# Two macaron layers: feed-forward, softmax attention, retention and gated row lookup

A Trainium2 kernel in raw Bass, and a series of changes to it. Each change is traced through the code, then its result is given.

The kernel keeps eight batches of 256 tokens in `x` and runs the ten stages of `SCHEDULE` over them. Each engine has its own program in one block; `pipeline` runs a stage as nine steps, with steps 1 to 6 in a three-trip `Fori` whose body holds two steps. In attention, PE computes scores into banks 0 and 1 so that DVE can take the maxima, recomputes them transposed into banks 2 to 5 for ACT's `Exp`, and multiplies by the values into bank 6. ACT copies bank 6 to `oT`, and PE turns `oT` through bank 7 for the division on DVE. Only explicit semaphore counts order the engines, and `wait` adds one for the semaphores that SP raises at the start.

## The inputs

The reference program's inputs, by name, type and shape:

~~~text
L0_attn_x: float32 [8, 256, 256]
L0_attn_w_qkv: float32 [256, 768]
L0_attn_w_proj: float32 [256, 256]
L0_ffn_w1: float32 [1024, 256]
L0_ffn_b1: float32 [1024]
L0_ffn_w2: float32 [256, 1024]
L0_ffn_b2: float32 [256]
L1_attn_w_qkv: float32 [256, 768]
L1_attn_w_g: float32 [256, 256]
L1_attn_w_proj: float32 [256, 256]
L1_attn_gn_weight: float32 [256]
L1_attn_gn_bias: float32 [256]
L1_ffn_gate_w: float32 [626, 256]
L1_ffn_gate_b: float32 [626]
L1_ffn_vector_pool: float32 [625, 33, 256]
~~~

## The kernel

This version passes the check below. Parts that the changes do not touch are left out, as marked.

~~~python
from contextlib import ExitStack
import concourse.bass as bass
import numpy as np
from concourse import mybir
P = 128
NB, T, D = 8, 256, 256
H, HD = 16, 16
F = 1024
NV, NL, LAYER = 625, 33, 16
KT = D // P
TT = T // P
FT = F // P
NS = NV + 1
NSH = NS // 2
LN_EPS = 1e-5
QUANT_EPS = 1e-8
PAIRS = H // 2
QUADS = H // 4
STEPS = NB + 1
F32 = mybir.dt.float32
F16 = mybir.dt.float16
BF16 = mybir.dt.bfloat16
U32 = mybir.dt.uint32
I32 = mybir.dt.int32
ALU = mybir.AluOpType
ACT = mybir.ActivationFunctionType
AX = mybir.AxisListType
RMAX = bass.bass_isa.ReduceOp.max
RADD = bass.bass_isa.ReduceOp.add
XN_SCALE = 1024.0
GELU_SCALE = 2.0 ** 14
QK_SCALE = (32.0, 0.5)
EXPONENT_BITS = 0x7F800000
SCHEDULE = [("ffn", 0), ("project", 0), ("attend", 0), ("output", 0), ("ffn", 1),
            ("gate", 0), ("project", 1), ("retain", 1), ("output", 1), ("gate", 1)]
NORM_OF = {("ffn", 0): 0, ("project", 0): 1, ("ffn", 1): 2, ("gate", 0): 3, ("project", 1): 4, ("gate", 1): 5}
UPDATE_OF = {("ffn", 0): 0, ("output", 0): 1, ("ffn", 1): 2, ("gate", 0): 3, ("output", 1): 4, ("gate", 1): 5}
# ... lines 38 to 75 left out
def macaron_kernel(nc, a, out, schedule=SCHEDULE):
    ctx = ExitStack()
    with ctx:
        def sb(name, shape, dt=F32):
            return ctx.enter_context(nc.sbuf_tensor(name, shape, dt))
        def sem(name):
            return ctx.enter_context(nc.semaphore(name))
# ... lines 83 to 171 left out
        def sc(i):
            return small[:, i:i + 1]
        H_SCALE, Y_SCALE, S_SCALE = 0, 1, (2, 3)
        ps = ctx.enter_context(nc.psum_tensor("ps", [P, 8, 512], F32))
        def bank(i, *shape):
            v = ps[:, i, :]
            if not shape:
                return v
            names = "abcd"[:len(shape)]
            return v.rearrange(f"p ({' '.join(names)}) -> p {' '.join(names)}",
                               **{c: s for c, s in zip(names, shape)})
        tr_bank = bank(0, KT, T)
        in_first, in_rest, in_ident, in_const, in_w1, in_w2, in_small, in_att, in_att1, in_gate, in_gatew, in_gn = (
            sem(n) for n in ("in_first", "in_rest", "in_ident", "in_const", "in_w1", "in_w2", "in_small", "in_att",
                             "in_att1", "in_gate", "in_gatew", "in_gn"))
        setup_dve, setup_pool, abs_summed, spread = (sem(n) for n in ("setup_dve", "setup_pool", "abs_summed", "spread"))
        constants_set, w1_quantized, w2_quantized, zeroed, att_scaled, gate_bias_set = (
            sem(n) for n in ("constants_set", "w1_quantized", "w2_quantized", "zeroed", "att_scaled", "gate_bias_set"))
        maxed = sem("maxed")
        x_ready, norm_step, var_ready, rstd_ready, xn_ready, turned, xT_ready = (
            sem(n) for n in ("x_ready", "norm_step", "var_ready", "rstd_ready", "xn_ready", "turned", "xT_ready"))
        xl_ready, h_done, gelu_done, hh_done, hl_done, y_done, bias_added = (
            sem(n) for n in ("xl_ready", "h_done", "gelu_done", "hh_done", "hl_done", "y_done", "bias_added"))
        projected, multiplied, roped, rh_ready, rl_ready, picked, stacked_act, stacked_dve = (
            sem(n) for n in ("projected", "multiplied", "roped", "rh_ready", "rl_ready", "picked",
                             "stacked_act", "stacked_dve"))
        vg_done, vg_kept = sem("vg_done"), sem("vg_kept")
        s_done, max_done, m_step, m_ready, m_turned, mT_ready, st_done, exp_done = (
            sem(n) for n in ("s_done", "max_done", "m_step", "m_ready", "m_turned", "mT_ready", "st_done", "exp_done"))
        vaug_ready, pv_done, o_kept, o_turned, recip_done, normed = (
            sem(n) for n in ("vaug_ready", "pv_done", "o_kept", "o_turned", "recip_done", "normed"))
        rs_done, masked, copied, centre_step, centred, gvar_ready, grstd_ready, gate_step, gated = (
            sem(n) for n in ("rs_done", "masked", "copied", "centre_step", "centred", "gvar_ready",
                             "grstd_ready", "gate_step", "gated"))
        out_copied, out_turned, oT_ready, out_done = (sem(n) for n in ("out_copied", "out_turned", "oT_ready", "out_done"))
        sc_done, sc_kept, top_step, index_ready, keep_ready, keep_step, keep_added = (
            sem(n) for n in ("sc_done", "sc_kept", "top_step", "index_ready", "keep_ready", "keep_step", "keep_added"))
        gathered = [sem("gathered0"), sem("gathered1")]
        stored = sem("stored")
        from_one = (o_turned, y_done, keep_added, x_ready, picked, normed, hl_done, hh_done, gated, centred)
        def wait(eng, s, value):
            if not (isinstance(value, int) and value <= 0):
                eng.wait_ge(s, value + (1 if s in from_one else 0))
        def wait_apart(eng, s, value):
            wait(eng, s, value)
            eng.nop(nofuse=True)
        def pipeline(eng, step):
            step(0, 0, 0)
            with eng.Fori(0, NB // 2 - 1) as i:
                step(i * 2 + 1, 1, i)
                step(i * 2 + 2, 0, i + 1)
            step(NB - 1, 1, NB // 2 - 1)
            step(NB, 0, NB // 2)
        def pipeline_by_two(eng, step):
# ... lines 226 to 229 left out
            for b in range(NB - 3, NB + 1):
                step(b, b % 2, b // 2)
        def following(b):
            return not isinstance(b, int) or b + 1 < NB
        def present(b):
            return not isinstance(b, int) or b < NB
        def preceding(b):
            return not isinstance(b, int) or b >= 1
        def tiles(b):
            return bass.ds(b * TT, TT)
        def tile(b, j):
            return bass.ds(b * TT + j, 1)
        def flat(ap):
            return ap
        block = ctx.enter_context(nc.Block())
        @block.sync
        def _(sp):
            for s in from_one:
                sp.sem_inc(s, 1)
            x_d = a["L0_attn_x"].rearrange("b (j p) d -> p (b j) d", p=P)
            sp.dma_start(ident[:], a["c_ident"]).then_inc(in_ident, 16)
            sp.dma_start(x[:, 0:TT, :], x_d[:, 0:TT, :]).then_inc(in_first, 16)
            sp.dma_start(w1raw, a["w1T"].rearrange("(k p) n -> p k n", p=P)).then_inc(in_w1, 16)
            sp.dma_start(b1s[:], a["b1P"]).then_inc(in_small, 16)
            sp.dma_start(w2raw, a["w2T"].rearrange("(k p) n -> p k n", p=P)).then_inc(in_w2, 16)
            sp.dma_start(b2h[:], a["L0_ffn_b2"].partition_broadcast(P)).then_inc(in_small, 16)
            sp.dma_start(x[:, TT:, :], x_d[:, TT:, :]).then_inc(in_rest, 16)
            for dst, name in ((picks[:].bitcast(F16), "c_pick"),
                              (minus.rearrange("p a b -> p (a b)"), "c_minus"),
                              (three[:], "c_three")):
                sp.dma_start(dst, a[name]).then_inc(in_const, 16)
            def attention_weights(r):
                if r == 1:
                    wait(sp, x_ready, 2 * NB)
                s = (in_att, in_att1)[r]
                sp.dma_start(wqkv[:], a[f"L{r}_attn_w_qkv"].rearrange("(k p) n -> p k n", p=P)).then_inc(s, 16)
                sp.dma_start(wproj[:], a[f"L{r}_attn_w_proj"].rearrange("(k p) n -> p k n", p=P)).then_inc(s, 16)
                for which in range(2):
                    sp.dma_start(tables[:, which], a["c_tables"][r, which]).then_inc(s, 16)
            attention_weights(0)
            sp.dma_start(gbraw, a["L1_ffn_gate_b"].partition_broadcast(P)).then_inc(in_gate, 16)
            sp.dma_start(wg[:], a["L1_attn_w_g"].rearrange("(k p) n -> p k n", p=P)).then_inc(in_gate, 16)
            gatew_d = a["gatewT"].rearrange("(k p) n -> p k n", p=P)
            if ("gate", 0) in schedule:
                attention_weights(1)
                sp.dma_start(gatew[0], gatew_d).then_inc(in_gatew, 16)
            if ("retain", 1) in schedule:
                wait(sp, picked, 2 * 8 * NB)
                sp.dma_start(gnw, a["L1_attn_gn_weight"].partition_broadcast(P)).then_inc(in_gn, 16)
                sp.dma_start(gnb, a["L1_attn_gn_bias"].partition_broadcast(P)).then_inc(in_gn, 16)
                sp.dma_start(causal, a["c_causal"]).then_inc(in_gn, 16)
            if ("gate", 1) in schedule:
                wait(sp, gated, TT * NB)
                sp.dma_start(gatew[1], gatew_d).then_inc(in_gatew, 16)
            last = UPDATE_OF[schedule[-1]]
            out_d = out.rearrange("b (j p) d -> p (b j) d", p=P)
            with sp.Fori(0, NB) as b:
                wait(sp, x_ready, b + (last * NB + 1))
                sp.dma_start(out_d[:, tiles(b), :], x[:, tiles(b), :]).then_inc(stored, 16)
            sp.wait_ge(stored, 16 * NB)
        @block.tensor
        def _(pe):
            def turn(n, p):
                wait(pe, xn_ready, n + 1)
                wait(pe, xT_ready, n)
                for k in range(KT):
                    for j in range(TT):
                        m = nc.tensor.transpose(tr_bank[:, k, j * P:(j + 1) * P], xn[:, p, j, k * P:(k + 1) * P], ident[:])
                m.then_inc(turned, 1)
            def ffn(r):
                l, u = NORM_OF["ffn", r], UPDATE_OF["ffn", r]
# ... lines 301 to 328 left out
                def step(b, p, h):
                    if present(b):
                        up(b, p)
                    if following(b):
                        turn(b + (l * NB + 1), 1 - p)
                    if preceding(b):
                        down(b - 1, 1 - p)
                pipeline(pe, step)
            def project(r):
# ... lines 338 to 343 left out
                def heads(b, p):
                    n = b + r * NB
                    wait(pe, xT_ready, b + (l * NB + 1))
                    for i, (w, c0) in enumerate(((wqkv, 0), (wrot, 0), (wqkv, D), (wrot, D))):
# ... lines 348 to 352 left out
                        m.then_inc(projected, 1)
                def tokens(w, c0, m0, p):
                    wait(pe, vg_kept, m0)
                    for j in range(TT):
# ... lines 357 to 374 left out
                def step(b, p, h):
                    if present(b):
                        heads(b, p)
                    if following(b):
                        turn(b + (l * NB + 1), 1 - p)
                    if preceding(b):
                        stacks(b - 1, 1 - p)
                    if present(b):
                        if r == 0:
                            tokens(wqkv, 2 * D, b, p)
                        else:
                            tokens(wqkv, 2 * D, b * 2 + NB, p)
                            tokens(wg, 0, b * 2 + (NB + 1), p)
                pipeline(pe, step)
            def stacks_done(r):
                pe.wait_ge(stacked_act, 8 * NB * (r + 1) + 2)
                pe.wait_ge(stacked_dve, 4 * NB * (r + 1) + 2)
            def turn_heads(b, p, r, tile_of=range(TT)):
                n = b + r * NB
                wait(pe, o_kept, n * QUADS + QUADS)
                for j in tile_of:
                    if r == 0:
                        if j == 0:
                            wait(pe, mT_ready, b + 2 if following(b) else NB)
                        wait(pe, normed, b * 2 + j)
                    else:
                        wait(pe, centred, b * 2 + j)
                    for q in range(QUADS):
                        m = nc.tensor.transpose(bank(7)[:, q * P:(q + 1) * P], oT[:, p, q, j * P:(j + 1) * P], ident[:])
                    m.then_inc(o_turned, 1)
            def values(b, p, q, r):
                n = b + r * NB
                wait(pe, vaug_ready, n + 1)
                wait(pe, o_kept, n * QUADS + q)
                for j in range(TT):
                    if r == 0:
                        wait(pe, exp_done, b * 8 + (2 * q + j + 1))
                    for g in range(4):
                        h = 4 * q + g
                        cols = slice(0, T) if r == 0 or j == 0 else slice(P, T)
                        rhs = probs[:, q % 2, j, g, 0:(T if r == 0 or j == 0 else P)]
                        m = nc.tensor.matmul(bank(6)[32 * g:32 * g + 32, cols], vaug[:, p, j, h, :], rhs,
                                             start=(j == 0), stop=(j == TT - 1), tile_position=(0, 32 * g))
                m.then_inc(pv_done, 1)
            def attend():
                copies = [0]
                def own(b):
                    if isinstance(b, int):
                        return b
                    copies[0] += 1
                    register = pe.alloc_register(f"batch_{copies[0]}")
                    pe.reg_mov(register, b)
                    return pe.snap(register, donate=True, min_val=1, max_val=NB - 1)
                def first_scores(b, s):
                    j, pair = s // PAIRS, s % PAIRS
                    wait(pe, max_done, b * 16 + (s - 1))
                    for e in range(2):
                        m = nc.tensor.matmul(bank(s % 2, 2, T)[:, e, :], qstack[:, bass.ds(b, 1), pair, j * P:(j + 1) * P],
                                             kstack[:, bass.ds(b, 1), pair, e, :], start=True, stop=True)
                    m.then_inc(s_done, 1)
                def turn_max(b, p):
                    wait(pe, m_ready, b + 1)
                    wait(pe, mT_ready, b)
                    wait_apart(pe, normed, b * 2 - 2)
                    for j in range(TT):
                        m = nc.tensor.transpose(bank(7)[0:3 * H, :].bitcast(BF16)[:, j * P:(j + 1) * P],
                                                mparts[:, p, j, :, :].rearrange("q a h -> q (a h)"), identb[:])
                    m.then_inc(m_turned, 1)
                def scores_T(b, p, q, j, half):
                    if q == 0 and j == 0 and half == 0:
                        wait(pe, mT_ready, b + 1)
                    if half == 0:
                        wait(pe, exp_done, b * 8 + (2 * q + j - 1))
                    for g in (2 * half, 2 * half + 1):
                        pair, e = (4 * q + g) // 2, g % 2
                        dst = bank(2 + 2 * j + g // 2, 2, T)[:, g % 2, :]
                        nc.tensor.matmul(dst, kstack[:, bass.ds(b, 1), pair, e, j * P:(j + 1) * P],
                                         qstack[:, bass.ds(b, 1), pair, :], start=True, stop=False)
                        m = nc.tensor.matmul(dst, minus[:, 4 * q + g, :], mT[:, p, :], start=False, stop=True)
                    if half == 1:
                        m.then_inc(st_done, 1)
                stacks_done(0)
                for s in range(2 * PAIRS):
                    first_scores(0, s)
                turn_max(0, 0)
                def step(b, p, h):
                    ahead = iter(range(2 * PAIRS))
                    def first():
                        s = next(ahead, None)
                        if s is not None and following(b):
                            first_scores(own(b + 1), s)
                    def unit(u):
                        mine = own(b)
                        for half in range(2):
                            scores_T(mine, p, u // 2, u % 2, half)
                            first()
                    if present(b):
                        unit(0)
                    if preceding(b):
                        values(b - 1, 1 - p, 3, 0)
                    if present(b):
                        first()
                        unit(1)
                        unit(2)
                    if preceding(b):
                        turn_heads(b - 1, 1 - p, 0, (0,))
                    if present(b):
                        first()
                        values(b, p, 0, 0)
                        first()
                        unit(3)
                        unit(4)
                    if preceding(b):
                        turn_heads(b - 1, 1 - p, 0, (1,))
                    if present(b):
                        values(b, p, 1, 0)
                        first()
                        unit(5)
                        unit(6)
                        values(b, p, 2, 0)
                        if following(b):
                            turn_max(b + 1, 1 - p)
                        unit(7)
                pipeline(pe, step)
            def retain():
                def scores_T(b, p, q):
                    for i, (kj, tj) in enumerate(((0, 0), (0, 1), (1, 1))):
                        if i == 0:
                            wait(pe, masked, b * 8 + (2 * q - 2))
                            wait(pe, copied, b * 4 + (q - 1))
                        for g in range(4):
                            pair, e = (4 * q + g) // 2, g % 2
                            m = nc.tensor.matmul(bank(3 * (q % 2) + i, 4, P)[:, g, :],
                                                 kstack[:, bass.ds(b, 1), pair, e, kj * P:(kj + 1) * P],
                                                 qstack[:, bass.ds(b, 1), pair, tj * P:(tj + 1) * P], start=True, stop=True)
                        m.then_inc(rs_done, 1)
                def weigh(b, p, q):
                    wait(pe, masked, b * 8 + (2 * q + 2))
                    wait(pe, copied, b * 4 + (q + 1))
                    values(b, p, q, 1)
                stacks_done(1)
                def step(b, p, h):
                    if present(b):
                        scores_T(b, p, 0)
                        scores_T(b, p, 1)
                        weigh(b, p, 0)
                    if preceding(b):
                        turn_heads(b - 1, 1 - p, 1)
                    if present(b):
                        scores_T(b, p, 2)
                        weigh(b, p, 1)
                        scores_T(b, p, 3)
                        weigh(b, p, 2)
                        weigh(b, p, 3)
# ... lines 529 to 540 left out
                def step(b, p, h):
                    if following(b):
                        turn_out(b + 1, 1 - p)
                    if present(b):
                        wait(pe, oT_ready, b + (r * NB + 1))
                        wait(pe, x_ready, b + (u * NB - 1))
                        for j in range(TT):
                            for k in range(KT):
                                m = nc.tensor.matmul(bank(1 + p, TT, D)[:, j, :], xT[:, p, k, j * P:(j + 1) * P],
                                                     wproj[:, k, :], start=(k == 0), stop=(k == KT - 1))
                        m.then_inc(out_done, 1)
# ... lines 552 to 558 left out
                def step(b, p, h):
                    if present(b):
                        n = b + r * NB
                        wait(pe, xT_ready, b + (l * NB + 1))
                        for j in range(TT):
                            wait(pe, sc_kept, n * 2 + (j - 1))
                            for half in range(2):
                                dst = bank(1 + 2 * j + half)[:, 0:NSH]
                                cols = slice(half * NSH, (half + 1) * NSH)
                                for k in range(KT):
                                    nc.tensor.matmul(dst, xT[:, p, k, j * P:(j + 1) * P], gatew[r][:, k, cols],
                                                     start=(k == 0), stop=False)
                                m = nc.tensor.matmul(dst, three[:], gateb[:, cols], start=False, stop=True)
                            m.then_inc(sc_done, 1)
                            if j == 0 and following(b):
                                turn(b + (l * NB + 1), 1 - p)
# ... lines 575 to 590 left out
        def _(act):
            copy = nc.scalar.activation
            def keep_turned(n, p):
                wait(act, turned, n + 1)
                nc.scalar.activation(xT[:, p], tr_bank, ACT.Copy).then_inc(xT_ready, 1)
            def ffn(r):
                l = NORM_OF["ffn", r]
                def parts(b, p):
                    wait(act, turned, b + (l * NB + 1))
                    nc.scalar.activation(xh[:, p], tr_bank, ACT.Copy, scale=XN_SCALE).then_inc(xT_ready, 1)
                def gelu(b, p):
                    n = b + r * NB
# ... lines 603 to 612 left out
                def step(b, p, h):
                    if present(b):
                        gelu(b, p)
                    if following(b):
                        parts(b + 1, 1 - p)
                pipeline(act, step)
            def project(r):
# ... lines 620 to 622 left out
                def high(b, p):
                    n = b + r * NB
                    wait(act, roped, n + 1)
                    wait(act, picked, n * 8 - 8)
                    nc.scalar.activation(rh[:, p], turn1, ACT.Copy).then_inc(rh_ready, 1)
                def stacks(b):
                    n = b + r * NB
                    for s in range(8):
# ... lines 631 to 634 left out
                        else:
                            m = nc.scalar.activation(kstack[0:64, bass.ds(b, 1), pair:pair + 2, 0, :],
                                                     bank(6 + s % 2, 2, T)[0:64], ACT.Copy)
                        m.then_inc(stacked_act, 1)
                def keep(dst, func, b, m0):
                    wait(act, vg_done, m0 + 1)
                    nc.scalar.activation(dst[:, tiles(b), :], bank(5, TT, D), func).then_inc(vg_kept, 1)
                keep_turned(l * NB, 0)
                def step(b, p, h):
                    if following(b):
                        keep_turned(b + (l * NB + 1), 1 - p)
                    if preceding(b):
                        stacks(b - 1)
                    if present(b):
                        high(b, p)
                        if r == 0:
                            keep(vout, ACT.Copy, b, b)
                        else:
                            keep(vout, ACT.Copy, b, b * 2 + NB)
                            keep(silug, ACT.Silu, b, b * 2 + (NB + 1))
                pipeline(act, step)
            def keep_heads(b, p, q, r):
                n = b + r * NB
                wait(act, pv_done, n * QUADS + (q + 1))
                if q == 0:
                    wait(act, o_turned, n * 2 - 2)
                if r == 0:
                    m = nc.scalar.activation(oT[:, p, q, :], bank(6)[:, 0:T], ACT.Copy)
                else:
                    m = nc.scalar.activation(oT[:, p, q, :], bank(6)[:, 0:T], ACT.Copy, scale=sc(S_SCALE[1]))
                m.then_inc(o_kept, 1)
            def attend():
                def keep_max(b, p):
                    wait(act, m_turned, b + 1)
                    nc.scalar.activation(mT[0:3 * H, p, :], bank(7)[0:3 * H, :].bitcast(BF16)[:, 0:T], ACT.Copy).then_inc(mT_ready, 1)
                def exps(b, q, tile_of=range(TT)):
                    for j in tile_of:
                        wait(act, st_done, b * 8 + (2 * q + j + 1))
                        wait(act, pv_done, b * QUADS + (q - 1))
                        nc.scalar.activation(probs[:, q % 2, j], ps[:, 2 + 2 * j:4 + 2 * j, :].rearrange("p a (b n) -> p (a b) n", b=2),
                                             ACT.Exp, scale=sc(S_SCALE[0])).then_inc(exp_done, 1)
                keep_max(0, 0)
                def step(b, p, h):
                    if present(b):
                        exps(b, 0)
                    if preceding(b):
                        keep_heads(b - 1, 1 - p, 3, 0)
                    if present(b):
                        exps(b, 1)
                        keep_heads(b, p, 0, 0)
                        exps(b, 2)
                        keep_heads(b, p, 1, 0)
                        exps(b, 3, (0,))
                        keep_heads(b, p, 2, 0)
                    if following(b):
                        keep_max(b + 1, 1 - p)
                    if present(b):
                        exps(b, 3, (1,))
                pipeline(act, step)
            def retain():
                def past(b, q):
                    wait(act, rs_done, b * 12 + (3 * q + 2))
                    wait(act, pv_done, b * QUADS + (NB * QUADS + q - 1))
                    nc.scalar.activation(probs[:, q % 2, 0, :, P:T], bank(3 * (q % 2) + 1, 4, P), ACT.Copy).then_inc(copied, 1)
                def step(b, p, h):
                    if present(b):
                        past(b, 0)
                        past(b, 1)
                        keep_heads(b, p, 0, 1)
                        past(b, 2)
                        keep_heads(b, p, 1, 1)
                        past(b, 3)
                        keep_heads(b, p, 2, 1)
                        keep_heads(b, p, 3, 1)
                pipeline(act, step)
            def output(r):
                def keep_out(b, p):
                    wait(act, out_turned, b + (r * NB + 1))
                    nc.scalar.activation(xT[:, p], tr_bank, ACT.Copy).then_inc(oT_ready, 1)
                keep_out(0, 0)
                def step(b, p, h):
                    if following(b):
                        keep_out(b + 1, 1 - p)
                pipeline(act, step)
            def gate(r):
# ... lines 720 to 728 left out
                def step(b, p, h):
                    if present(b):
                        n = b + r * NB
                        for j in range(TT):
                            wait(act, sc_done, n * 2 + (j + 1))
                            wait(act, top_step, n * 7 + (2 * j - 4))
                            nc.scalar.activation(scores[:, j, :].rearrange("p (a n) -> p a n", a=2),
                                                 ps[:, 1 + 2 * j:3 + 2 * j, 0:NSH], ACT.Copy).then_inc(sc_kept, 1)
                            if j == 0 and following(b):
                                keep_turned(b + (l * NB + 1), 1 - p)
                            if j == 0 and preceding(b):
                                keeping(b - 1, 1 - p)
                    else:
                        keeping(b - 1, 1 - p)
# ... lines 743 to 763 left out
        def _(dve):
            V = nc.vector
# ... lines 766 to 770 left out
            def power_below(dst, src):
                link(V.tensor_scalar(dst.bitcast(I32), src.bitcast(I32), EXPONENT_BITS, None, ALU.bitwise_and))
# ... lines 773 to 782 left out
            def first_setup():
                dve.wait_ge(in_small, 32)
                link(V.tensor_reduce(sc(10), b1s[:], AX.X, ALU.max, apply_absolute_value=True))
                V.tensor_scalar(b2h[:], b2h[:], 0.5, None, ALU.mult).then_inc(maxed, 1)
                dve.wait_ge(spread, 1)
                link(V.tensor_scalar(sc(15), sc(16), float(D), None, ALU.add))
# ... lines 789 to 809 left out
            def attention_setup(r):
                dve.wait_ge((in_att, in_att1)[r], 16 * 4)
                V.tensor_reduce(sc(22), wqkv[:, :, 0:2 * D], AX.XY, ALU.max, apply_absolute_value=True).then_inc(maxed, 1)
                for k in range(KT):
                    V.tensor_scalar(wrot[:, k, 0:2 * D:2], wqkv[:, k, 1:2 * D:2], -1.0, None, ALU.mult)
# ... lines 815 to 822 left out
                t = table[:]
                V.tensor_scalar(t, t, sc(27), None, ALU.mult).then_inc(att_scaled, 1)
            def moments(l, b, p, free=None):
                n = b + l * NB
                if l == 0:
# ... lines 828 to 840 left out
                wait(dve, norm_step, n * 4 + 4)
                V.tensor_scalar(ve[:, p, :], mv[:, p, :, 1], LN_EPS, None, ALU.add).then_inc(var_ready, 1)
            def normalise(l, b, p):
                n = b + l * NB
# ... lines 845 to 850 left out
            def norm(l, b, p):
                moments(l, b, p)
                normalise(l, b, p)
# ... lines 854 to 880 left out
                def step(b, p, h):
                    if following(b):
                        norm(l, b + 1, 1 - p)
                        low(b + 1, 1 - p)
                    if r == 0 and isinstance(b, int) and b == 0:
                        second_setup()
                    if present(b):
                        gelu_low(b, p)
                    if preceding(b):
                        add(b - 1)
                pipeline(dve, step)
            def project(r):
# ... lines 893 to 907 left out
                def stacks(b):
                    n = b + r * NB
                    for s in range(4, 8):
                        pair = 2 * (s % 4)
                        wait(dve, picked, n * 8 + (s + 1))
                        V.tensor_copy(kstack[64:P, bass.ds(b, 1), pair:pair + 2, 1, :], bank(6 + s % 2, 2, T)[64:P]).then_inc(stacked_dve, 1)
                norm(l, 0, 0)
                def step(b, p, h):
                    if following(b):
                        norm(l, b + 1, 1 - p)
                    if present(b):
                        multiply(b)
                    if preceding(b):
                        stacks(b - 1)
                    if present(b):
                        low(b, p)
                pipeline(dve, step)
            def attend():
                def maxima(b, p, lo, hi):
                    for s in range(lo, hi):
                        j, pair = s // PAIRS, s % PAIRS
                        wait(dve, s_done, b * 16 + (s + 1))
                        V.tensor_reduce(mx[:, p, j, 2 * pair:2 * pair + 2], bank(s % 2, 2, T), AX.X, ALU.max).then_inc(max_done, 1)
                def max_parts(b, p):
                    wait(dve, max_done, b * 16 + 16)
                    V.tensor_copy(mparts[:, p, :, 0, :], mx[:, p]).then_inc(m_step, 1)
                    wait(dve, m_step, b * 3 + 1)
# ... lines 935 to 939 left out
                def divide(b, tile_of):
                    for j in tile_of:
                        wait(dve, o_turned, b * 2 + (j + 1))
                        heads = bank(7, H, 32)
                        V.reciprocal(recip.unsqueeze(2), heads[:, :, HD:HD + 1]).then_inc(recip_done, 1)
# ... lines 945 to 949 left out
                def step(b, p, h):
                    if following(b):
                        maxima(b + 1, 1 - p, 0, 8)
                    if preceding(b):
                        divide(b - 1, (0,))
                    if following(b):
                        maxima(b + 1, 1 - p, 8, 14)
                    if preceding(b):
                        divide(b - 1, (1,))
                    if following(b):
                        maxima(b + 1, 1 - p, 14, 16)
                        max_parts(b + 1, 1 - p)
                pipeline(dve, step)
            def retain():
                def mask(b, q):
                    for i, j in ((0, 0), (2, 1)):
                        wait(dve, rs_done, b * 12 + (3 * q + i + 1))
                        if j == 0:
                            wait(dve, pv_done, b * QUADS + (NB * QUADS + q - 1))
                        V.tensor_tensor(probs[:, q % 2, j, :, 0:P], bank(3 * (q % 2) + i, 4, P),
                                        causal.unsqueeze(1).to_broadcast([P, 4, P]), ALU.mult).then_inc(masked, 1)
                def centre(b):
                    wait(dve, gated, b * 2)
                    for j in range(TT):
                        wait(dve, o_turned, b * 2 + (2 * NB + j + 1))
                        heads = bank(7, H, 32)[:, :, 0:HD]
                        V.tensor_reduce(gsum, heads, AX.X, ALU.add).then_inc(centre_step, 1)
                        wait(dve, centre_step, b * 10 + (5 * j + 1))
                        V.tensor_scalar(gneg, gsum, -1.0 / HD, None, ALU.mult).then_inc(centre_step, 1)
                        wait(dve, centre_step, b * 10 + (5 * j + 2))
                        V.tensor_tensor(yc[:, j], heads, gneg.unsqueeze(2).to_broadcast([P, H, HD]), ALU.add).then_inc(centred, 1)
                        wait(dve, centred, b * 2 + (j + 1))
                        V.tensor_tensor(ysq[:], yc[:, j], yc[:, j], ALU.mult).then_inc(centre_step, 1)
                        wait(dve, centre_step, b * 10 + (5 * j + 3))
                        V.tensor_reduce(gvar, ysq[:], AX.X, ALU.add).then_inc(centre_step, 1)
                        wait(dve, centre_step, b * 10 + (5 * j + 4))
                        V.tensor_scalar(gve[:, j, :], gvar, 1.0 / HD, LN_EPS, ALU.mult, ALU.add).then_inc(centre_step, 1)
                        wait(dve, centre_step, b * 10 + (5 * j + 5))
                def step(b, p, h):
                    if present(b):
                        mask(b, 0)
                        mask(b, 1)
                    if preceding(b):
                        centre(b - 1)
                    if present(b):
                        mask(b, 2)
                        mask(b, 3)
# ... lines 997 to 999 left out
                def step(b, p, h):
                    if present(b):
                        wait(dve, out_done, b + (r * NB + 1))
                        xb = x[:, tiles(b), :]
                        V.tensor_tensor(xb, bank(1 + p, TT, D), xb, ALU.add).then_inc(x_ready, 1)
                pipeline(dve, step)
            def gate(r):
# ... lines 1007 to 1019 left out
                def choose(b, p):
                    n = b + r * NB
                    wait(dve, top_step, n * 7 + 5)
                    V.tensor_scalar(safe[:, p, :, :], found[:, p, :, 0:1], float(NV - 1), None, ALU.min).then_inc(index_ready, 1)
                    V.tensor_scalar(keep[:, p, 0, :], found[:, p, :, 0], float(NV), 0.5, ALU.is_equal, ALU.mult).then_inc(top_step, 1)
                    wait(dve, top_step, n * 7 + 6)
# ... lines 1026 to 1042 left out
                def step(b, p, h):
                    more = not isinstance(b, int) or b + 2 < NB
                    if present(b):
                        save(b, p)
                        if more:
                            moments(l, b + 2, p, (b + r * NB) * 7 + 1)
                        best(b, p, 0)
                        if more:
                            normalise(l, b + 2, p)
                        best(b, p, 1)
                        choose(b, p)
                    if preceding(b):
                        add(b - 1, 1 - p, h - 1 if p == 0 else h)
# ... lines 1056 to 1074 left out
        def _(pool):
            G = nc.gpsimd
# ... lines 1077 to 1096 left out
                def step(b, p, h):
                    if following(b):
                        root(b + (l * NB + 1), 1 - p)
                    if r == 0 and isinstance(b, int) and b == 0:
                        late_setup()
                    if present(b):
                        gelu_high(b, p)
                        bias(b)
# ... lines 1105 to 1124 left out
                def step(b, p, h):
                    if following(b):
                        root(b + (l * NB + 1), 1 - p)
                    if present(b):
                        n = b + r * NB
                        wait(pool, multiplied, n * 4 + 4)
                        G.tensor_tensor(turn1, turn1, turn2, ALU.add).then_inc(roped, 1)
                pipeline(pool, step)
            def augment(b, p, r):
                n = b + r * NB
                wait(pool, pv_done, n * QUADS - QUADS)
                wait(pool, vg_kept, (b + 1) if r == 0 else (b * 2 + (NB + 1)))
                G.tensor_copy(vaug[:, p, :, :, 0:HD].rearrange("p j h d -> p (j h) d"),
                              vout[:, tiles(b), :].rearrange("p j (h d) -> p (j h) d", h=H)).then_inc(vaug_ready, 1)
            def attend():
                augment(0, 0, 0)
                def step(b, p, h):
                    if following(b):
                        augment(b + 1, 1 - p, 0)
                pipeline(pool, step)
            def retain():
                def gating(b):
                    for j in range(TT):
                        wait(pool, centre_step, b * 10 + (5 * j + 5))
                        G.tensor_tensor(grstd[:, j, :], gve[:, j, :], powers[:], ALU.pow).then_inc(gate_step, 1)
                        wait(pool, gate_step, b * 8 + (4 * j + 1))
                        y = yc[:, j]
                        yf = y.rearrange("p h d -> p (h d)")
                        G.tensor_tensor(y, y, grstd[:, j, :].unsqueeze(2).to_broadcast([P, H, HD]), ALU.mult).then_inc(gate_step, 1)
                        wait(pool, gate_step, b * 8 + (4 * j + 2))
                        G.tensor_tensor(yf, yf, gnw, ALU.mult).then_inc(gate_step, 1)
                        wait(pool, gate_step, b * 8 + (4 * j + 3))
                        G.tensor_tensor(yf, yf, gnb, ALU.add).then_inc(gate_step, 1)
                        wait(pool, gate_step, b * 8 + (4 * j + 4))
                        G.tensor_tensor(vout[:, tile(b, j), :], yf.unsqueeze(1), silug[:, tile(b, j), :], ALU.mult).then_inc(gated, 1)
                augment(0, 0, 1)
                pool.wait_ge(in_gn, 48)
                def step(b, p, h):
                    if following(b):
                        augment(b + 1, 1 - p, 1)
                    if preceding(b):
                        gating(b - 1)
                pipeline(pool, step)
            def output(r):
                def fetch(b, p):
# ... lines 1170 to 1172 left out
                    else:
                        wait(pool, gated, b * 2 + 2)
                    wait(pool, out_turned, n - 1)
                    G.tensor_copy(xn[:, p], vout[:, tiles(b), :]).then_inc(out_copied, 1)
                wait(pool, o_turned, 2 * (r * NB + NB - 1))
                fetch(0, 0)
                def step(b, p, h):
                    if following(b):
                        fetch(b + 1, 1 - p)
                pipeline(pool, step)
            def gate(r):
                l, u = NORM_OF["gate", r], UPDATE_OF["gate", r]
                def gather(b, p):
# ... lines 1186 to 1188 left out
                    for j in range(TT):
                        G.indirect_dma_start(out=repl[:, p, j, :], out_offset=None, in_=a["rows"],
                                             in_offset=bass.IndirectOffsetOnAxis(ap=safe[:, p, j, :], axis=0)).then_inc(gathered[p], 16)
                root(l * NB, 0)
                root(l * NB + 1, 1)
                def step(b, p, h):
                    if not isinstance(b, int) or b + 2 < NB:
                        root(b + (l * NB + 2), p)
                    if present(b):
                        gather(b, p)
# ... lines 1199 to 1226 left out
def kernel(**inputs):
# ... lines 1228 to 1231 left out
    args = {n: nc.dram_tensor(f"in_{n}", v.shape, mybir.dt.from_np(v.dtype), kind="ExternalInput").ap()
            for n, v in arrays.items()}
    out = nc.dram_tensor("out_x", (NB, T, D), F32, kind="ExternalOutput").ap()
# ... lines 1235 to 1238 left out
~~~

## The check

Each version is built for the chip and then run in the instruction-level simulator with its race detector on. The run must end, and the outputs must be finite and agree with the reference within bounds. A version can fail by a data race (a PSUM bank conflict among them), a semaphore race, a deadlock, NaN or inf, wrong values, a read of memory that it has not written, or a refusal by the build. The simulator fills memory that was never written with NaN and refuses most reads of bytes that still belong to an earlier tile.

## Change 1, to the kernel above

~~~diff
--- before.py
+++ after.py
@@ -405,33 +405,27 @@
             def values(b, p, q, r):
                 n = b + r * NB
                 wait(pe, vaug_ready, n + 1)
-                wait(pe, o_kept, n * QUADS + q)
+                wait(pe, o_kept, n * QUADS + (q - 1))
                 for j in range(TT):
                     if r == 0:
                         wait(pe, exp_done, b * 8 + (2 * q + j + 1))
                     for g in range(4):
                         h = 4 * q + g
-                        cols = slice(0, T) if r == 0 or j == 0 else slice(P, T)
+                        c0 = T * (q % 2)
+                        cols = slice(c0, c0 + T) if r == 0 or j == 0 else slice(c0 + P, c0 + T)
                         rhs = probs[:, q % 2, j, g, 0:(T if r == 0 or j == 0 else P)]
                         m = nc.tensor.matmul(bank(6)[32 * g:32 * g + 32, cols], vaug[:, p, j, h, :], rhs,
                                              start=(j == 0), stop=(j == TT - 1), tile_position=(0, 32 * g))
                 m.then_inc(pv_done, 1)
             def attend():
-                copies = [0]
-                def own(b):
-                    if isinstance(b, int):
-                        return b
-                    copies[0] += 1
-                    register = pe.alloc_register(f"batch_{copies[0]}")
-                    pe.reg_mov(register, b)
-                    return pe.snap(register, donate=True, min_val=1, max_val=NB - 1)
-                def first_scores(b, s):
-                    j, pair = s // PAIRS, s % PAIRS
-                    wait(pe, max_done, b * 16 + (s - 1))
-                    for e in range(2):
-                        m = nc.tensor.matmul(bank(s % 2, 2, T)[:, e, :], qstack[:, bass.ds(b, 1), pair, j * P:(j + 1) * P],
-                                             kstack[:, bass.ds(b, 1), pair, e, :], start=True, stop=True)
-                    m.then_inc(s_done, 1)
+                def first_scores(b, lo, hi):
+                    for s in range(lo, hi):
+                        j, pair = s // PAIRS, s % PAIRS
+                        wait(pe, max_done, b * 16 + (s - 1))
+                        for e in range(2):
+                            m = nc.tensor.matmul(bank(s % 2, 2, T)[:, e, :], qstack[:, bass.ds(b, 1), pair, j * P:(j + 1) * P],
+                                                 kstack[:, bass.ds(b, 1), pair, e, :], start=True, stop=True)
+                        m.then_inc(s_done, 1)
                 def turn_max(b, p):
                     wait(pe, m_ready, b + 1)
                     wait(pe, mT_ready, b)
@@ -440,55 +434,43 @@
                         m = nc.tensor.transpose(bank(7)[0:3 * H, :].bitcast(BF16)[:, j * P:(j + 1) * P],
                                                 mparts[:, p, j, :, :].rearrange("q a h -> q (a h)"), identb[:])
                     m.then_inc(m_turned, 1)
-                def scores_T(b, p, q, j, half):
-                    if q == 0 and j == 0 and half == 0:
+                def scores_T(b, p, q, j):
+                    if q == 0 and j == 0:
                         wait(pe, mT_ready, b + 1)
-                    if half == 0:
-                        wait(pe, exp_done, b * 8 + (2 * q + j - 1))
-                    for g in (2 * half, 2 * half + 1):
+                    wait(pe, exp_done, b * 8 + (2 * q + j - 1))
+                    for g in range(4):
                         pair, e = (4 * q + g) // 2, g % 2
                         dst = bank(2 + 2 * j + g // 2, 2, T)[:, g % 2, :]
                         nc.tensor.matmul(dst, kstack[:, bass.ds(b, 1), pair, e, j * P:(j + 1) * P],
                                          qstack[:, bass.ds(b, 1), pair, :], start=True, stop=False)
                         m = nc.tensor.matmul(dst, minus[:, 4 * q + g, :], mT[:, p, :], start=False, stop=True)
-                    if half == 1:
-                        m.then_inc(st_done, 1)
+                    m.then_inc(st_done, 1)
                 stacks_done(0)
-                for s in range(2 * PAIRS):
-                    first_scores(0, s)
+                first_scores(0, 0, 16)
                 turn_max(0, 0)
-                def step(b, p, h):
-                    ahead = iter(range(2 * PAIRS))
-                    def first():
-                        s = next(ahead, None)
-                        if s is not None and following(b):
-                            first_scores(own(b + 1), s)
+                ahead = (0, 3, 6, 8, 11, 14, 16, 16, 16)
+                def step(b, p, h):
                     def unit(u):
-                        mine = own(b)
-                        for half in range(2):
-                            scores_T(mine, p, u // 2, u % 2, half)
-                            first()
+                        scores_T(b, p, u // 2, u % 2)
+                        if following(b):
+                            first_scores(b + 1, ahead[u], ahead[u + 1])
                     if present(b):
                         unit(0)
                     if preceding(b):
                         values(b - 1, 1 - p, 3, 0)
                     if present(b):
-                        first()
                         unit(1)
                         unit(2)
                     if preceding(b):
                         turn_heads(b - 1, 1 - p, 0, (0,))
                     if present(b):
-                        first()
                         values(b, p, 0, 0)
-                        first()
                         unit(3)
                         unit(4)
                     if preceding(b):
                         turn_heads(b - 1, 1 - p, 0, (1,))
                     if present(b):
                         values(b, p, 1, 0)
-                        first()
                         unit(5)
                         unit(6)
                         values(b, p, 2, 0)
@@ -656,12 +638,11 @@
             def keep_heads(b, p, q, r):
                 n = b + r * NB
                 wait(act, pv_done, n * QUADS + (q + 1))
-                if q == 0:
-                    wait(act, o_turned, n * 2 - 2)
+                wait(act, o_turned, n * 2 - 2)
                 if r == 0:
-                    m = nc.scalar.activation(oT[:, p, q, :], bank(6)[:, 0:T], ACT.Copy)
+                    m = nc.scalar.activation(oT[:, p, q, :], bank(6, 2, T)[:, q % 2, :], ACT.Copy)
                 else:
-                    m = nc.scalar.activation(oT[:, p, q, :], bank(6)[:, 0:T], ACT.Copy, scale=sc(S_SCALE[1]))
+                    m = nc.scalar.activation(oT[:, p, q, :], bank(6, 2, T)[:, q % 2, :], ACT.Copy, scale=sc(S_SCALE[1]))
                 m.then_inc(o_kept, 1)
             def attend():
                 def keep_max(b, p):
~~~

The change makes `values` alternate between the two halves of `bank(6)` by `q % 2` under a looser `o_kept` wait, has `keep_heads` read the matching half, regroups the attention scores, and drops `own`. Two things are to be checked: whether PE writing one half of `bank(6)` is kept apart from ACT reading the other, and whether PE's registers suffice for the indices in `scores_T` and `first_scores`.

On ACT, `keep_heads(b, p, 0, 0)` waits for `pv_done`, reads the first half of bank 6 on all 128 partitions through `bank(6, 2, T)[:, q % 2, :]`, and then raises `o_kept`. On PE, `values(b, p, 1, 0)` writes the second half. `T` is 256 fp32 columns, so both halves lie in one 2,048-byte bank.

At batch 0 and `q` 1, `wait(pe, o_kept, n * QUADS + (q - 1))` asks for 0, which `wait` drops. What remains towards ACT is `exp_done` at 3 and, for `j` 1, at 4. ACT's order is `exps(b, 0)`, `exps(b, 1)`, `keep_heads(b, p, 0, 0)`: four exponentials precede the read, so neither count covers it. PE can write bank 6 while ACT reads it. The Trainium skill's PSUM page says that such a pair collides in a shared bank and quadrant even at disjoint columns, so the halves give no protection on a chip.

A plain index is no fault in itself: `scores_T` in `retain` already slices `kstack` and `qstack` on PE with a plain `b`. The unordered access to bank 6 is what breaks.

Verdict: it fails with a data race.

Result: the version failed with a data race.

~~~text
PsumBankConflict: PSUM bank conflict (core 0): PE WRITE(ps) and the earlier Activation READ(ps) both use PSUM bank 6, partitions 0-31, and nothing orders them: the earlier instruction is Activation instruction #168 and engine PE is only synchronized with Activation instructions through #166. Two engines may not access one 2048-byte PSUM bank within the same 32-partition quadrant at the same time, reads included and whether or not their bytes overlap (here partitions 0-127 on Activation and 0-31 on PE): the bank is one single-ported RAM per partition and the hardware does not arbitrate. On trn2 the NEFF runs to completion and NRT reports TRAINIUM_NC_ERROR_TYPE_PSUM_COLLISION (NRT_EXEC_COMPLETED_WITH_ERR, code 1004), a colliding read can return corrupted data and a colliding Activation or DVE write is mostly dropped; measured for every pairing of a PE write, an Activation read or write and a DVE read or write in one block, clean across quadrants and across banks. Order the two with a semaphore wait, or put them on different banks. (neuron-cc's scheduler fences such pairs, in a pass concourse does not run; Tile serializes the accesses to each PSUM bank.)
[cut]
~~~

## Change 2, to the kernel above

~~~diff
--- before.py
+++ after.py
@@ -425,13 +425,14 @@
                     register = pe.alloc_register(f"batch_{copies[0]}")
                     pe.reg_mov(register, b)
                     return pe.snap(register, donate=True, min_val=1, max_val=NB - 1)
-                def first_scores(b, s):
-                    j, pair = s // PAIRS, s % PAIRS
-                    wait(pe, max_done, b * 16 + (s - 1))
-                    for e in range(2):
-                        m = nc.tensor.matmul(bank(s % 2, 2, T)[:, e, :], qstack[:, bass.ds(b, 1), pair, j * P:(j + 1) * P],
-                                             kstack[:, bass.ds(b, 1), pair, e, :], start=True, stop=True)
-                    m.then_inc(s_done, 1)
+                def first_scores(b, lo, hi):
+                    for s in range(lo, hi):
+                        j, pair = s // PAIRS, s % PAIRS
+                        wait(pe, max_done, b * 16 + (s - 1))
+                        for e in range(2):
+                            m = nc.tensor.matmul(bank(s % 2, 2, T)[:, e, :], qstack[:, bass.ds(b, 1), pair, j * P:(j + 1) * P],
+                                                 kstack[:, bass.ds(b, 1), pair, e, :], start=True, stop=True)
+                        m.then_inc(s_done, 1)
                 def turn_max(b, p):
                     wait(pe, m_ready, b + 1)
                     wait(pe, mT_ready, b)
@@ -440,55 +441,43 @@
                         m = nc.tensor.transpose(bank(7)[0:3 * H, :].bitcast(BF16)[:, j * P:(j + 1) * P],
                                                 mparts[:, p, j, :, :].rearrange("q a h -> q (a h)"), identb[:])
                     m.then_inc(m_turned, 1)
-                def scores_T(b, p, q, j, half):
-                    if q == 0 and j == 0 and half == 0:
+                def scores_T(b, p, q, j):
+                    if q == 0 and j == 0:
                         wait(pe, mT_ready, b + 1)
-                    if half == 0:
-                        wait(pe, exp_done, b * 8 + (2 * q + j - 1))
-                    for g in (2 * half, 2 * half + 1):
+                    wait(pe, exp_done, b * 8 + (2 * q + j - 1))
+                    for g in range(4):
                         pair, e = (4 * q + g) // 2, g % 2
                         dst = bank(2 + 2 * j + g // 2, 2, T)[:, g % 2, :]
                         nc.tensor.matmul(dst, kstack[:, bass.ds(b, 1), pair, e, j * P:(j + 1) * P],
                                          qstack[:, bass.ds(b, 1), pair, :], start=True, stop=False)
                         m = nc.tensor.matmul(dst, minus[:, 4 * q + g, :], mT[:, p, :], start=False, stop=True)
-                    if half == 1:
-                        m.then_inc(st_done, 1)
+                    m.then_inc(st_done, 1)
                 stacks_done(0)
-                for s in range(2 * PAIRS):
-                    first_scores(0, s)
+                first_scores(0, 0, 16)
                 turn_max(0, 0)
-                def step(b, p, h):
-                    ahead = iter(range(2 * PAIRS))
-                    def first():
-                        s = next(ahead, None)
-                        if s is not None and following(b):
-                            first_scores(own(b + 1), s)
+                ahead = (0, 3, 6, 8, 11, 14, 16, 16, 16)
+                def step(b, p, h):
                     def unit(u):
-                        mine = own(b)
-                        for half in range(2):
-                            scores_T(mine, p, u // 2, u % 2, half)
-                            first()
+                        scores_T(own(b), p, u // 2, u % 2)
+                        if following(b):
+                            first_scores(own(b + 1), ahead[u], ahead[u + 1])
                     if present(b):
                         unit(0)
                     if preceding(b):
                         values(b - 1, 1 - p, 3, 0)
                     if present(b):
-                        first()
                         unit(1)
                         unit(2)
                     if preceding(b):
                         turn_heads(b - 1, 1 - p, 0, (0,))
                     if present(b):
-                        first()
                         values(b, p, 0, 0)
-                        first()
                         unit(3)
                         unit(4)
                     if preceding(b):
                         turn_heads(b - 1, 1 - p, 0, (1,))
                     if present(b):
                         values(b, p, 1, 0)
-                        first()
                         unit(5)
                         unit(6)
                         values(b, p, 2, 0)
~~~

The change issues `scores_T` a whole unit at a time, gives `first_scores` a range taken from `ahead`, and calls `own` for `b` and `b + 1` in each unit. Two things are to be checked: whether the `max_done` and `o_turned` waits can always be met in the new order of `first_scores` and `turn_heads`, and whether PE's registers suffice for the copies that `own` makes.

In a step DVE runs maxima 0 to 7 of batch `b + 1`, `divide(b - 1, (0,))`, maxima 8 to 13, `divide(b - 1, (1,))`, then maxima 14 and 15. `first_scores` for `s` waits until maxima 0 to `s - 2` are done, so score 10 is the first that needs the first divide. That divide waits for `o_turned` from `turn_heads(b - 1, 1 - p, 0, (0,))`, which PE issues after unit 2, when `ahead` has released scores 0 to 7. Units 3 and 4 release 8 to 13, tile 1 is turned next, and unit 5 releases 14 and 15 before `turn_max`. `keep_heads` at `q` 0 needs `o_turned` only through batch `b - 2`, turned a step earlier. No wait depends on later PE work.

`own` allocates only for a non-integer index, so only in the `Fori` body of two steps. It is now called twice in each of 8 units: 32 copies in the body. The kernel above makes 8 for `mine` and 16 in `first` per step, 48 in all, and holds `mine` across a `first`. Now the copy of `b` has its last use before that of `b + 1` is made.

Verdict: it passes the check.

Result: the version passed the check.

## Change 3, on top of change 2

~~~diff
--- before.py
+++ after.py
@@ -411,7 +411,8 @@
                         wait(pe, exp_done, b * 8 + (2 * q + j + 1))
                     for g in range(4):
                         h = 4 * q + g
-                        cols = slice(0, T) if r == 0 or j == 0 else slice(P, T)
+                        c0 = T * (q % 2)
+                        cols = slice(c0, c0 + T) if r == 0 or j == 0 else slice(c0 + P, c0 + T)
                         rhs = probs[:, q % 2, j, g, 0:(T if r == 0 or j == 0 else P)]
                         m = nc.tensor.matmul(bank(6)[32 * g:32 * g + 32, cols], vaug[:, p, j, h, :], rhs,
                                              start=(j == 0), stop=(j == TT - 1), tile_position=(0, 32 * g))
~~~

The change makes `values` write its output to the first or second `T` columns of `bank(6)` according to `q % 2`, and leaves its waits and `keep_heads` as they are. Two things are to be checked: whether `keep_heads` reads the columns of `bank(6)` that `values` wrote for each `q`, and whether both `j` matmuls of a group accumulate into the same columns after `start`.

In `values`, `c0 = T * (q % 2)` puts the output of `q` 0 and 2 into columns 0 to 255 of `bank(6)` and that of `q` 1 and 3 into columns 256 to 511. `keep_heads` still reads `bank(6)[:, 0:T]` for every `q`. The waits are those of one shared half: `pv_done` at `n * QUADS + (q + 1)` before the copy, and `o_kept` at `n * QUADS + q` before the next write, so PE and ACT stay apart on the bank. At `q` 1 columns 0 to 255 still hold the output of `q` 0, so `oT[:, p, 1, :]` receives heads 0 to 3 in place of heads 4 to 7. At `q` 3 heads 8 to 11 stand in for 12 to 15.

For accumulation, `c0` depends on `q` alone. Both `j` matmuls therefore share a half, and with `r` 1 the second covers its upper `P` columns. `start` falls on `j` 0 only, when the other half's group is already closed, so the sums themselves are right.

Every copied number is written and finite, but half of the heads in attention and in retention are duplicates of others, and the output is wrong.

Verdict: it gives wrong values.

Result: the version gave wrong values.

~~~text
output 0 (8, 256, 256): relative error 3.838e-01 (under 2e-2 is asked for); farthest at (6, 46, 69): -19.745004653930664 for 415.6085205078125
~~~
